# Single-core mLSTM cross-attention plus ternary gated FFN, hand-synchronised over five engines and software-pipelined across the batch

A Trainium2 kernel in raw Bass, reviewed for correctness before it was run.

## The reference

~~~python
import numpy as np
import jax
import jax.numpy as jnp
def _softmax(x, axis=-1):
    return jax.nn.softmax(x, axis=axis)
def _gelu(x):
    return jax.nn.gelu(x, approximate=True)
def _silu(x):
    return jax.nn.silu(x)
def _sigmoid(x):
    return jax.nn.sigmoid(x)
def _layernorm(x, axis=-1, eps=1e-05):
    m = jnp.mean(x, axis=axis, keepdims=True)
    v = jnp.var(x, axis=axis, keepdims=True)
    return (x - m) / jnp.sqrt(v + eps)
def _scatter_add(tgt, idx, src, axis=0):
    return tgt.at[idx].add(src)
def _segment_sum(src, seg, n):
    return jax.ops.segment_sum(src, seg, n)
kernel_name = 'mk_xattn_ffn_d1_seqx_r4_3c2c3c'
def setup_inputs(seed: int=0):
    np.random.seed(seed)
    _w = jnp.asarray
    def _rec_inputs():
        import jax
        import jax.numpy as jnp
        _rk = jax.random.key(seed)
        x = -0.0002928 + 1 * jax.random.normal(jax.random.fold_in(_rk, 1), (16, 256, 256), jnp.float32)
        _lenS = 256 - jax.random.randint(jax.random.fold_in(_rk, 7), (16,), 0, max(1, 256 // 4) + 1, jnp.int32)
        _lenS2 = 256 - jax.random.randint(jax.random.fold_in(_rk, 8), (16,), 0, max(1, 256 // 4) + 1, jnp.int32)
        _ctx_1024P = jax.random.normal(jax.random.fold_in(_rk, 11), (16, 16, 256), jnp.float32)
        _ctx_1024c = jax.random.dirichlet(jax.random.fold_in(_rk, 511), 0.3 * jnp.ones((16,), jnp.float32), (16, 256))
        _ctx_1024t = jnp.einsum('bsk,bkd->bsd', _ctx_1024c, _ctx_1024P)
        _ctx_1024t = _ctx_1024t * jax.lax.rsqrt(jnp.mean(jnp.square(_ctx_1024t)) + 1e-12) * 0.953939
        ctx_1024 = -1.39393e-06 + 0.999914 * (_ctx_1024t + 0.3 * jax.random.normal(jax.random.fold_in(_rk, 611), (16, 256, 256), jnp.float32))
        return (x, ctx_1024)
    x, ctx_1024 = _rec_inputs()
    def _L0_xattn_setup():
        import jax, jax.numpy as jnp
        import numpy as np
        B, S, DIM, NH = (2, 512, 256, 8)
        DH = DIM // NH
        GATE_SOFT_CAP = 15.0
        BACKEND_EPS = 5e-05
        NORM_EPS = 1e-06
        def _mlstm_parallel(q, k, v, i_pre, f_pre):
            log_fg = jax.nn.log_sigmoid(f_pre)
            lf_cs = jnp.cumsum(log_fg, axis=-1)
            lf = jnp.concatenate([jnp.zeros_like(lf_cs[..., :1]), lf_cs], axis=-1)
            log_d = lf[..., 1:, None] - lf[..., None, 1:] + i_pre[..., None, :]
            t_idx = jnp.arange(q.shape[2])
            mask = t_idx[:, None] >= t_idx[None, :]
            log_d = jnp.where(mask, log_d, -jnp.inf)
            m = jnp.max(log_d, axis=-1, keepdims=True)
            d_mat = jnp.exp(log_d - m)
            scores = jnp.einsum('bhtd,bhsd->bhts', q, k) * (1.0 / np.sqrt(DH))
            s_mat = scores * d_mat
            denom = jnp.maximum(jnp.abs(jnp.sum(s_mat, axis=-1, keepdims=True)), jnp.exp(-m)) + BACKEND_EPS
            return jnp.einsum('bhts,bhsd->bhtd', s_mat, v) / denom
        key = jax.random.key(seed)
        kq, kk, kv, kw = jax.random.split(key, 4)
        q = jax.random.normal(kq, (B, S, DIM), dtype=jnp.float32)
        k = jax.random.normal(kk, (B, S, DIM), dtype=jnp.float32)
        v = jax.random.normal(kv, (B, S, DIM), dtype=jnp.float32)
        ifgate_w = 0.02 * jax.random.normal(kw, (2 * NH, 3 * DIM), dtype=jnp.float32)
        ifgate_b = jnp.concatenate([jnp.full((NH,), -10.0, dtype=jnp.float32), jnp.linspace(3.0, 6.0, NH, dtype=jnp.float32)])
        outnorm_w = jnp.zeros((DIM,), dtype=jnp.float32)
        return {'q': q, 'k': k, 'v': v, 'ifgate_w': ifgate_w, 'ifgate_b': ifgate_b, 'outnorm_w': outnorm_w}
    _L0_xattn_all = _L0_xattn_setup()
    _L0_xattn_in = {k: v for k, v in _L0_xattn_all.items() if k in ('ifgate_w', 'ifgate_b', 'outnorm_w')}
    del _L0_xattn_all
    def _L0_ffn_setup():
        import jax, jax.numpy as jnp
        import numpy as np
        D_IN, D_HID = (256, 1024)
        def _ternary(key, shape):
            return jax.random.randint(key, shape, -1, 2).astype(jnp.float32)
        def _tlin(x, w, s):
            return jnp.einsum('bsi,oi->bso', x, w) * s
        key = jax.random.key(seed)
        ks = jax.random.split(key, 12)
        inv = lambda fan: 1.0 / np.sqrt(fan).astype(np.float32)
        return {'x': jax.random.normal(ks[0], (4, 512, D_IN), dtype=jnp.float32), 'w1_w': _ternary(ks[1], (D_HID, D_IN)), 'w1_s': jax.random.uniform(ks[2], (D_HID,), dtype=jnp.float32) * inv(D_IN), 'w2_w': _ternary(ks[3], (D_HID, D_IN)), 'w2_s': jax.random.uniform(ks[4], (D_HID,), dtype=jnp.float32) * inv(D_IN), 'h1_w': _ternary(ks[5], (D_HID, D_HID)), 'h1_s': jax.random.uniform(ks[6], (D_HID,), dtype=jnp.float32) * inv(D_HID), 'h2_w': _ternary(ks[7], (D_HID, D_HID)), 'h2_s': jax.random.uniform(ks[8], (D_HID,), dtype=jnp.float32) * inv(D_HID), 'w3_w': _ternary(ks[9], (D_IN, D_HID)), 'w3_s': jax.random.uniform(ks[10], (D_IN,), dtype=jnp.float32) * inv(D_HID)}
    _L0_ffn_all = _L0_ffn_setup()
    _L0_ffn_in = {k: v for k, v in _L0_ffn_all.items() if k in ('w1_w', 'w1_s', 'w2_w', 'w2_s', 'h1_w', 'h1_s', 'h2_w', 'h2_s', 'w3_w', 'w3_s')}
    del _L0_ffn_all
    return {'x': x, 'ctx_1024': ctx_1024, 'L0_xattn_ifgate_w': _L0_xattn_in['ifgate_w'], 'L0_xattn_ifgate_b': _L0_xattn_in['ifgate_b'], 'L0_xattn_outnorm_w': _L0_xattn_in['outnorm_w'], 'L0_ffn_w1_w': _L0_ffn_in['w1_w'], 'L0_ffn_w1_s': _L0_ffn_in['w1_s'], 'L0_ffn_w2_w': _L0_ffn_in['w2_w'], 'L0_ffn_w2_s': _L0_ffn_in['w2_s'], 'L0_ffn_h1_w': _L0_ffn_in['h1_w'], 'L0_ffn_h1_s': _L0_ffn_in['h1_s'], 'L0_ffn_h2_w': _L0_ffn_in['h2_w'], 'L0_ffn_h2_s': _L0_ffn_in['h2_s'], 'L0_ffn_w3_w': _L0_ffn_in['w3_w'], 'L0_ffn_w3_s': _L0_ffn_in['w3_s']}
def reference(x, ctx_1024, L0_xattn_ifgate_w, L0_xattn_ifgate_b, L0_xattn_outnorm_w, L0_ffn_w1_w, L0_ffn_w1_s, L0_ffn_w2_w, L0_ffn_w2_s, L0_ffn_h1_w, L0_ffn_h1_s, L0_ffn_h2_w, L0_ffn_h2_s, L0_ffn_w3_w, L0_ffn_w3_s):
    import jax
    import jax.numpy as jnp
    def _L0_xattn_ref(q, k, v, ifgate_w, ifgate_b, outnorm_w):
        import jax, jax.numpy as jnp
        import numpy as np
        B, S, DIM, NH = (2, 512, 256, 8)
        DH = DIM // NH
        GATE_SOFT_CAP = 15.0
        BACKEND_EPS = 5e-05
        NORM_EPS = 1e-06
        def _mlstm_parallel(q, k, v, i_pre, f_pre):
            log_fg = jax.nn.log_sigmoid(f_pre)
            lf_cs = jnp.cumsum(log_fg, axis=-1)
            lf = jnp.concatenate([jnp.zeros_like(lf_cs[..., :1]), lf_cs], axis=-1)
            log_d = lf[..., 1:, None] - lf[..., None, 1:] + i_pre[..., None, :]
            t_idx = jnp.arange(q.shape[2])
            mask = t_idx[:, None] >= t_idx[None, :]
            log_d = jnp.where(mask, log_d, -jnp.inf)
            m = jnp.max(log_d, axis=-1, keepdims=True)
            d_mat = jnp.exp(log_d - m)
            scores = jnp.einsum('bhtd,bhsd->bhts', q, k) * (1.0 / np.sqrt(DH))
            s_mat = scores * d_mat
            denom = jnp.maximum(jnp.abs(jnp.sum(s_mat, axis=-1, keepdims=True)), jnp.exp(-m)) + BACKEND_EPS
            return jnp.einsum('bhts,bhsd->bhtd', s_mat, v) / denom
        b, s, dim = q.shape
        gate_in = jnp.concatenate([q, k, v], axis=-1)
        pre = gate_in @ ifgate_w.T + ifgate_b
        pre = GATE_SOFT_CAP * jnp.tanh(pre / GATE_SOFT_CAP)
        i_pre = pre[..., :NH].transpose(0, 2, 1)
        f_pre = pre[..., NH:].transpose(0, 2, 1)
        qh = q.reshape(b, s, NH, DH).transpose(0, 2, 1, 3)
        kh = k.reshape(b, s, NH, DH).transpose(0, 2, 1, 3)
        vh = v.reshape(b, s, NH, DH).transpose(0, 2, 1, 3)
        h = _mlstm_parallel(qh, kh, vh, i_pre, f_pre)
        rrms = jax.lax.rsqrt(jnp.mean(h * h, axis=-1, keepdims=True) + NORM_EPS)
        gain = (1.0 + outnorm_w).reshape(1, NH, 1, DH)
        h = h * rrms * gain
        return h.transpose(0, 2, 1, 3).reshape(b, s, dim)
    def _L0_ffn_ref(x, w1_w, w1_s, w2_w, w2_s, h1_w, h1_s, h2_w, h2_s, w3_w, w3_s):
        import jax, jax.numpy as jnp
        import numpy as np
        D_IN, D_HID = (256, 1024)
        def _ternary(key, shape):
            return jax.random.randint(key, shape, -1, 2).astype(jnp.float32)
        def _tlin(x, w, s):
            return jnp.einsum('bsi,oi->bso', x, w) * s
        h = jax.nn.silu(_tlin(x, w1_w, w1_s)) * _tlin(x, w2_w, w2_s)
        h = jax.nn.gelu(_tlin(h, h1_w, h1_s), approximate=False)
        h = jax.nn.gelu(_tlin(h, h2_w, h2_s), approximate=False)
        return _tlin(h, w3_w, w3_s)
    x = x + _L0_xattn_ref(_layernorm(x, axis=-1), ctx_1024, ctx_1024, L0_xattn_ifgate_w, L0_xattn_ifgate_b, L0_xattn_outnorm_w)
    x = x + _L0_ffn_ref(_layernorm(x, axis=-1), L0_ffn_w1_w, L0_ffn_w1_s, L0_ffn_w2_w, L0_ffn_w2_s, L0_ffn_h1_w, L0_ffn_h1_s, L0_ffn_h2_w, L0_ffn_h2_s, L0_ffn_w3_w, L0_ffn_w3_s)
    return x
_drawn_inputs = setup_inputs
def setup_inputs(seed=0):
    import zlib
    import numpy as np
    out = dict(_drawn_inputs(seed))
    spreads = {'L0_xattn_outnorm_w': (0.0, 0.1)}
    factors = {}
    for name, (base, spread) in spreads.items():
        noise = np.random.default_rng([zlib.crc32(name.encode()), seed]).standard_normal(out[name].shape)
        drawn = base * np.exp(spread * noise) if base else spread * noise
        out[name] = jnp.asarray(drawn.astype(out[name].dtype))
    for name, factor in factors.items():
        out[name] = (out[name] * factor).astype(out[name].dtype)
    return out
~~~

## The kernel

A first version; none has passed the check yet.

The kernel runs layernorm, chunked mLSTM attention with a carried state, a second layernorm and a four-layer ternary FFN for 16 sequences of 256 tokens. FFN weights stay resident in SBUF as float32r, and activations are split into a high and a low float32r part so that the products keep nearly fp32 accuracy. Attention for sequence `i + 1` is interleaved into the FFN of sequence `i`. Semaphores with loop-dependent thresholds order the engines, and PSUM is divided into four FFN banks and four attention banks.

~~~python
from contextlib import ExitStack
import numpy as np
import concourse.bass as bass
from concourse import mybir
ALU = mybir.AluOpType
ACT = mybir.ActivationFunctionType
AX = mybir.AxisListType
F32 = mybir.dt.float32
F32R = mybir.dt.float32r
I32 = mybir.dt.int32
P = 128
BATCH, SEQ, DIM = 16, 256, 256
HEADS, DH = 8, 32
HID = 1024
TILES = SEQ // P
CH = DIM // P
KH = HID // P
ROWGRP = P // DH
DV = DH + 1
CAP = 15.0
SCORE_SCALE = float(1.0 / np.sqrt(DH))
BACKEND_EPS, RMS_EPS, LN_EPS = 5e-05, 1e-06, 1e-05
MASKED = 1e30
RSQRT_SEED = 0x5F3759DF
UNIT = 1024
N_W1 = CH * HID // UNIT
UNIT_W1, UNIT_W2 = 0, N_W1
UNIT_H1 = 2 * N_W1
UNIT_H2 = UNIT_H1 + KH
UNIT_W3 = UNIT_H2 + KH
UNITS = UNIT_W3 + KH * DIM // UNIT
STAGE = 4
ROW_G, ROW_FLOOR, ROW_CHUNK = 0, 32, 64
ROWS = ROW_CHUNK + HEADS
GATE_COLS = ROW_FLOOR + HEADS
RSQRT_STEPS = 11
LN_STEPS = 2 * TILES + 1 + RSQRT_STEPS
MIX_STEPS = 10 + RSQRT_STEPS
CHAIN = 2 * LN_STEPS + MIX_STEPS
def build(nc, x, ctx_tok, ctx_t, gate_w, gate_b, outnorm_w, w_all, scales, w3_s, out):
    with ExitStack() as stack:
        def sb(name, shape, dt=F32):
            return stack.enter_context(nc.sbuf_tensor(name, shape, dt))
        def sem(name):
            return stack.enter_context(nc.semaphore(name))
        m_rows = nc.dram_tensor("m_rows", [HEADS, SEQ], F32, kind="Internal").ap()
        wgt = sb("wgt", [P, UNITS * UNIT], F32R)
        stage = sb("stage", [P, STAGE, UNIT])
        h_hi = [sb(f"h_hi{n}", [P, KH, SEQ], F32R) for n in range(2)]
        h_lo = [sb(f"h_lo{n}", [P, KH, SEQ], F32R) for n in range(2)]
        z2_hi = sb("z2_hi", [P, CH, SEQ], F32R)
        z2_lo = sb("z2_lo", [P, CH, SEQ], F32R)
        silu_a = sb("silu_a", [P, 2, SEQ])
        h_f = sb("h_f", [P, 2, SEQ])
        gelu_f = sb("gelu_f", [P, 2, SEQ])
        scl = sb("scl", [P, 4, KH])
        w3s_b = sb("w3s_b", [P, DIM])
        gain_b = sb("gain_b", [P, DIM])
        ident = sb("ident", [P, P])
        head_mask = sb("head_mask", [P, CH, ROWGRP, DV])
        gw_in = sb("gw_in", [P, 3 * CH, 2 * HEADS])
        gw = sb("gw", [P, 2 * CH, GATE_COLS])
        gb_in = sb("gb_in", [GATE_COLS, 1])
        gb = sb("gb", [GATE_COLS, 1])
        x_in = sb("x_in", [P, TILES, DIM])
        x1 = sb("x1", [P, TILES, DIM])
        x1_ffn = sb("x1_ffn", [P, TILES, DIM])
        y_scaled = sb("y_scaled", [P, TILES, DIM])
        y_out = sb("y_out", [P, TILES, DIM])
        ctxT = sb("ctxT", [P, CH, SEQ])
        v_aug = sb("v_aug", [P, TILES, HEADS, DV])
        k_wt = sb("k_wt", [P, HEADS, DH])
        z = sb("z", [P, TILES, DIM])
        zT = sb("zT", [P, CH, SEQ])
        rows = sb("rows", [ROWS, SEQ])
        f_row = sb("f_row", [HEADS, SEQ])
        m_row = sb("m_row", [HEADS, SEQ])
        m_all = sb("m_all", [P, HEADS, SEQ])
        cols = sb("cols", [P, TILES, ROWS])
        e_cols = sb("e_cols", [P, TILES, 2, HEADS])
        floor = sb("floor", [P, TILES, HEADS])
        smat = sb("smat", [P, ROWGRP, TILES, CH, P])
        state = sb("state", [P, CH * ROWGRP * DV])
        num = sb("num", [P, TILES, HEADS, DV])
        far = sb("far", [P, HEADS, DV])
        h_att = sb("h_att", [P, TILES * HEADS, DH])
        h_sq = sb("h_sq", [P, TILES * HEADS, DH])
        stats = sb("stats", [P, TILES, 6])
        mv = sb("mv", [P, TILES, 2])
        nw = sb("nw", [P, 4, TILES * HEADS])
        den = sb("den", [P, 2, TILES * HEADS])
        ps_f = [stack.enter_context(nc.psum_tensor(f"ps_f{n}", [P, 2, SEQ], F32)) for n in range(4)]
        ps_a = [stack.enter_context(nc.psum_tensor(f"ps_a{n}", [P, 512], F32)) for n in range(4)]
        s_const = sem("s_const")
        s_ident = sem("s_ident")
        s_gw = sem("s_gw")
        s_gain = sem("s_gain")
        s_unit = [sem(f"s_unit{n}") for n in range(STAGE)]
        s_wgt = sem("s_wgt")
        s_xin = sem("s_xin")
        s_ctx = sem("s_ctx")
        s_v = sem("s_v")
        s_chain = sem("s_chain")
        s_z = sem("s_z")
        s_zT = sem("s_zT")
        s_zTe = sem("s_zTe")
        s_gate = sem("s_gate")
        s_gact = sem("s_gact")
        s_rows = sem("s_rows")
        s_mst = sem("s_mst")
        s_mall = sem("s_mall")
        s_mask = sem("s_mask")
        s_colT = sem("s_colT")
        s_cols = sem("s_cols")
        s_ecols = sem("s_ecols")
        s_floor = sem("s_floor")
        s_exp = sem("s_exp")
        s_qk = sem("s_qk")
        s_smat = sem("s_smat")
        s_kwt = sem("s_kwt")
        s_st = sem("s_st")
        s_state = sem("s_state")
        s_pv = sem("s_pv")
        s_far = sem("s_far")
        s_x1 = sem("s_x1")
        s_z2 = sem("s_z2")
        s_z2T = sem("s_z2T")
        s_z2hi = sem("s_z2hi")
        s_z2lo = sem("s_z2lo")
        s_x1f = sem("s_x1f")
        s_ab = sem("s_ab")
        s_silu = sem("s_silu")
        s_hf = sem("s_hf")
        s_hi1 = sem("s_hi1")
        s_lo1 = sem("s_lo1")
        s_mm = sem("s_mm")
        s_gelu = sem("s_gelu")
        s_hi = sem("s_hi")
        s_lo = sem("s_lo")
        s_ymm = sem("s_ymm")
        s_ysc = sem("s_ysc")
        s_y = sem("s_y")
        s_out = sem("s_out")
        s_near = sem("s_near")
        s_gained = sem("s_gained")
        block = stack.enter_context(nc.Block())
        @block.sync
        def _(sp):
            def load_inputs(j):
                sp.wait_ge(s_x1, j)
                sp.wait_ge(s_gw, 1)
                sp.dma_start(x_in[:], x[bass.ds(j, 1)].rearrange("b p t d -> (b p) t d")).then_inc(s_xin, 16)
                sp.wait_ge(s_qk, j)
                sp.wait_ge(s_gw, 1)
                sp.dma_start(ctxT[:], ctx_t[bass.ds(j, 1)].rearrange("b p c t -> (b p) c t")).then_inc(s_ctx, 16)
                sp.wait_ge(s_pv, j)
                sp.wait_ge(s_gw, 1)
                sp.dma_start(v_aug[:], ctx_tok[bass.ds(j, 1)].rearrange("b p t h d -> (b p) t h d")).then_inc(s_v, 16)
            def spread_max(j):
                sp.wait_ge(s_rows, 6 * j + 3)
                sp.wait_ge(s_mall, 16 * j)
                sp.dma_start(m_rows, m_row[:]).then_inc(s_mst, 16)
                sp.wait_ge(s_mst, 16 * j + 16)
                sp.wait_ge(s_exp, ROWGRP * j)
                sp.dma_start(m_all[:], m_rows.rearrange("(o h) t -> o h t", o=1).to_broadcast([P, HEADS, SEQ])).then_inc(s_mall, 16)
            def unit(u):
                if u >= STAGE:
                    sp.wait_ge(s_wgt, u - STAGE + 1)
                sp.dma_start(stage[:, u % STAGE], w_all[u]).then_inc(s_unit[u % STAGE], 16)
            load_inputs(0)
            sp.dma_start(gw_in[:], gate_w).then_inc(s_const, 16)
            sp.wait_ge(s_gw, 1)
            sp.dma_start(gb_in[ROW_G:ROW_G + HEADS], gate_b[0]).then_inc(s_const, 16)
            sp.dma_start(gb_in[ROW_FLOOR:ROW_FLOOR + HEADS], gate_b[1]).then_inc(s_const, 16)
            sp.dma_start(gain_b[:], outnorm_w.to_broadcast([P, DIM])).then_inc(s_const, 16)
            sp.dma_start(scl[:], scales).then_inc(s_const, 16)
            sp.dma_start(w3s_b[:], w3_s.to_broadcast([P, DIM])).then_inc(s_const, 16)
            for u in range(UNITS):
                unit(u)
                if u == UNIT_H1 + 4:
                    spread_max(0)
            with sp.Fori(1, BATCH) as j:
                load_inputs(j)
                spread_max(j)
        @block.gpsimd
        def _(pool):
            pool.memset(gb_in[:], 0.0).then_inc(s_gw, 1)
            pool.memset(ident[:], 0.0).then_inc(s_ident, 1)
            pool.memset(head_mask[:], SCORE_SCALE).then_inc(s_ident, 1)
            pool.wait_ge(s_ident, 2)
            pool.affine_select(out=ident[:], in_=ident[:], compare_op=ALU.not_equal, fill=1.0, base=0,
                               pattern=[[-1, P]], channel_multiplier=1).then_inc(s_ident, 1)
            pool.affine_select(out=head_mask[:], in_=head_mask[:], compare_op=ALU.is_ge, fill=0.0, base=0,
                               pattern=[[0, CH], [-DH, ROWGRP], [0, DV]], channel_multiplier=1).then_inc(s_ident, 1)
            pool.wait_ge(s_ident, 4)
            pool.affine_select(out=head_mask[:], in_=head_mask[:], compare_op=ALU.is_ge, fill=0.0, base=DH - 1,
                               pattern=[[0, CH], [DH, ROWGRP], [0, DV]], channel_multiplier=-1).then_inc(s_ident, 1)
            def mask_future(j):
                pool.wait_ge(s_mall, 16 * j + 16)
                pool.wait_ge(s_ident, 5)
                for t in range(TILES):
                    part = m_all[:, :, t * P:(t + 1) * P]
                    pool.affine_select(out=part, in_=part, compare_op=ALU.is_ge, fill=MASKED, base=0,
                                       pattern=[[0, HEADS], [1, P]], channel_multiplier=-1).then_inc(s_mask, 1)
            def weigh_keys(j):
                pool.wait_ge(s_ecols, j + 1)
                pool.wait_ge(s_v, 16 * j + 16)
                pool.wait_ge(s_st, j)
                w = e_cols[:, 0, 1, :].rearrange("p (h o) -> p h o", o=1).to_broadcast([P, HEADS, DH])
                pool.tensor_tensor(k_wt[:], v_aug[:, 0, :, 0:DH], w, ALU.mult).then_inc(s_kwt, 1)
            def keep_residual(i):
                pool.wait_ge(s_x1, i + 1)
                pool.wait_ge(s_ident, 5)
                pool.tensor_copy(x1_ffn[:], x1[:]).then_inc(s_x1f, 1)
            def store(i):
                pool.wait_ge(s_y, TILES * i + TILES)
                pool.wait_ge(s_ident, 5)
                pool.dma_start(out[bass.ds(i, 1)].rearrange("b p t d -> (b p) t d"), y_out[:]).then_inc(s_out, 16)
                pool.wait_ge(s_out, 16 * i + 16)
            mask_future(0)
            weigh_keys(0)
            with pool.Fori(0, BATCH - 1) as i:
                keep_residual(i)
                mask_future(i + 1)
                weigh_keys(i + 1)
                store(i)
            keep_residual(BATCH - 1)
            store(BATCH - 1)
            pool.wait_ge(s_mst, 16 * BATCH)
        @block.scalar
        def _(act):
            def take_zT(j):
                act.wait_ge(s_zT, j + 1)
                act.activation(zT[:].rearrange("p c t -> p (c t)"), ps_a[0][:], ACT.Copy).then_inc(s_zTe, 1)
            def soft_cap(j):
                act.wait_ge(s_gate, j + 1)
                act.activation(rows[ROW_G:ROW_G + HEADS], ps_a[1][ROW_G:ROW_G + HEADS, 0:SEQ], ACT.Tanh,
                               bias=gb[ROW_G:ROW_G + HEADS], scale=1.0 / CAP).then_inc(s_gact, 1)
                act.activation(f_row[:], ps_a[1][ROW_FLOOR:ROW_FLOOR + HEADS, 0:SEQ], ACT.Tanh,
                               bias=gb[ROW_FLOOR:ROW_FLOOR + HEADS], scale=1.0 / CAP).then_inc(s_gact, 1)
            def softplus(j):
                act.wait_ge(s_gact, 4 * j + 2)
                act.activation(f_row[:], f_row[:], ACT.Exp, scale=-CAP).then_inc(s_gact, 1)
                act.wait_ge(s_gact, 4 * j + 3)
                act.activation(f_row[:], f_row[:], ACT.Ln, bias=1.0).then_inc(s_gact, 1)
            def decay(j):
                act.wait_ge(s_cols, j + 1)
                for k, r0 in enumerate((ROW_FLOOR, ROW_CHUNK)):
                    last = act.activation(e_cols[:, :, k, :], cols[:, :, r0:r0 + HEADS], ACT.Exp)
                last.then_inc(s_ecols, 1)
                act.wait_ge(s_mask, TILES * (j + 1))
                act.wait_ge(s_pv, j)
                for r in range(ROWGRP):
                    for t in range(TILES):
                        for c in range(CH):
                            h = c * ROWGRP + r
                            last = act.activation(smat[:, r, t, c, :], m_all[:, h, t * P:(t + 1) * P], ACT.Exp,
                                                  bias=cols[:, t, ROW_G + h:ROW_G + h + 1], scale=-1.0)
                    last.then_inc(s_exp, 1)
            def take_near(j):
                act.wait_ge(s_pv, j + 1)
                act.activation(num[:, 0].rearrange("p h d -> p (h d)"), ps_a[0][:, 0:HEADS * DV], ACT.Copy).then_inc(s_near, 1)
            def take_z2T(j):
                act.wait_ge(s_z2T, j + 1)
                act.activation(z2_hi[:].rearrange("p c t -> p (c t)"), ps_a[0][:], ACT.Copy).then_inc(s_z2hi, 1)
            def silu(i, m):
                act.wait_ge(s_ab, KH * i + m + 1)
                act.activation(silu_a[:, m % 2], ps_f[m % 4][:, 0], ACT.Silu, scale=scl[:, 0, m:m + 1]).then_inc(s_silu, 1)
            def hi_1(i, m):
                act.wait_ge(s_hf, KH * i + m + 1)
                act.activation(h_hi[0][:, m], h_f[:, m % 2], ACT.Copy).then_inc(s_hi1, 1)
            def gelu(i, layer, m):
                n = 2 * KH * i + KH * layer + m
                act.wait_ge(s_mm, n + 1)
                if not (layer == 0 and m < 2):
                    act.wait_ge(s_lo, n - 1)
                act.activation(gelu_f[:, m % 2], ps_f[m % 4][:, m // 4], ACT.Gelu,
                               scale=scl[:, 2 + layer, m:m + 1]).then_inc(s_gelu, 1)
                act.wait_ge(s_gelu, n + 1)
                act.activation(h_hi[1 - layer][:, m], gelu_f[:, m % 2], ACT.Copy).then_inc(s_hi, 1)
            def convert(u):
                act.wait_ge(s_unit[u % STAGE], 16 * (u // STAGE + 1))
                act.activation(wgt[:, u * UNIT:(u + 1) * UNIT], stage[:, u % STAGE], ACT.Copy).then_inc(s_wgt, 1)
            def ffn(i, j):
                for m in range(KH):
                    silu(i, m)
                    if m >= 1:
                        hi_1(i, m - 1)
                    if j is not None and m == 5:
                        take_zT(j)
                hi_1(i, KH - 1)
                if j is not None:
                    soft_cap(j)
                    softplus(j)
                for m in range(KH):
                    gelu(i, 0, m)
                if j is not None:
                    decay(j)
                for m in range(KH):
                    gelu(i, 1, m)
                    if j is not None and m == 6:
                        take_near(j)
                if j is not None:
                    take_z2T(j)
            act.wait_ge(s_gw, 3)
            take_zT(0)
            soft_cap(0)
            softplus(0)
            for u in range(UNITS // 2):
                convert(u)
            decay(0)
            for u in range(UNITS // 2, UNITS):
                convert(u)
            take_near(0)
            take_z2T(0)
            act.wait_ge(s_const, 16 * 6)
            with act.Fori(0, BATCH - 1) as i:
                ffn(i, i + 1)
            ffn(BATCH - 1, None)
        @block.vector
        def _(dve):
            count = [0]
            def link(j, ins):
                count[0] += 1
                ins.then_inc(s_chain, 1)
                dve.wait_ge(s_chain, CHAIN * j + count[0])
            def rsqrt(j, n):
                v, half, prod, y = (nw[:, k, 0:n] for k in range(4))
                link(j, dve.tensor_scalar(half.bitcast(I32), v.bitcast(I32), 1, None, ALU.logical_shift_right))
                link(j, dve.tensor_scalar(y.bitcast(I32), half.bitcast(I32), -1.0, float(RSQRT_SEED), ALU.mult, ALU.add))
                for _ in range(3):
                    link(j, dve.tensor_tensor(prod, y, y, ALU.mult))
                    link(j, dve.scalar_tensor_tensor(prod, prod, -0.5, v, ALU.mult, ALU.mult))
                    link(j, dve.scalar_tensor_tensor(y, prod, 1.5, y, ALU.add, ALU.mult))
            def layernorm(j, src, done):
                for t in range(TILES):
                    link(j, dve.bn_stats(stats[:, t], src[:, t]))
                dve.wait_ge(s_ident, 5)
                for t in range(TILES):
                    link(j, dve.bn_aggr(mv[:, t], stats[:, t]))
                link(j, dve.tensor_scalar(nw[:, 0, 0:TILES], mv[:, :, 1], LN_EPS, None, ALU.add))
                rsqrt(j, TILES)
                for t in range(TILES):
                    last = dve.tensor_scalar(z[:, t], src[:, t], mv[:, t, 0:1], nw[:, 3, t:t + 1], ALU.subtract, ALU.mult)
                last.then_inc(done, 1)
            def norm_1(j):
                count[0] = 0
                dve.wait_ge(s_xin, 16 * j + 16)
                dve.wait_ge(s_z2T, j)
                layernorm(j, x_in, s_z)
            def scans(j):
                dve.wait_ge(s_gact, 4 * j + 4)
                dve.tensor_tensor_scan(f_row[:], f_row[:], f_row[:], 0.0, ALU.add, ALU.max).then_inc(s_rows, 1)
                dve.wait_ge(s_rows, 6 * j + 1)
                g = rows[ROW_G:ROW_G + HEADS]
                dve.scalar_tensor_tensor(g, g, CAP, f_row[:], ALU.mult, ALU.add).then_inc(s_rows, 1)
                dve.wait_ge(s_rows, 6 * j + 2)
                dve.wait_ge(s_mst, 16 * j)
                dve.tensor_tensor_scan(m_row[:], g, g, -MASKED, ALU.max, ALU.max).then_inc(s_rows, 1)
                dve.wait_ge(s_rows, 6 * j + 3)
                c = m_row[:, P - 1:P]
                dve.tensor_tensor(rows[ROW_FLOOR:ROW_FLOOR + HEADS], f_row[:], m_row[:], ALU.subtract).then_inc(s_rows, 1)
                dve.tensor_scalar(rows[ROW_CHUNK:ROW_CHUNK + HEADS, 0:P], g[:, 0:P], c, None, ALU.subtract).then_inc(s_rows, 1)
                dve.tensor_scalar(rows[ROW_CHUNK:ROW_CHUNK + HEADS, P:SEQ], m_row[:, P:SEQ], -1.0, c, ALU.mult, ALU.add)\
                   .then_inc(s_rows, 1)
            def take_cols(j):
                dve.wait_ge(s_colT, j + 1)
                dve.tensor_copy(cols[:].rearrange("p t r -> p (t r)"), ps_a[1][:, 0:TILES * ROWS]).then_inc(s_cols, 1)
            def weigh_scores(j):
                dve.wait_ge(s_ecols, j + 1)
                dve.tensor_scalar(floor[:], e_cols[:, :, 0, :], BACKEND_EPS, None, ALU.add).then_inc(s_floor, 1)
                dve.wait_ge(s_qk, j + 1)
                for r in range(ROWGRP):
                    dve.wait_ge(s_exp, ROWGRP * j + r + 1)
                    s = smat[:, r].rearrange("p t c q -> p (t c q)")
                    dve.scalar_tensor_tensor(s, ps_a[r][:], SCORE_SCALE, s, ALU.mult, ALU.mult).then_inc(s_smat, 1)
            def take_state(j):
                dve.wait_ge(s_st, j + 1)
                dve.tensor_tensor(state[:], ps_a[2][:, 0:CH * ROWGRP * DV],
                                  head_mask[:].rearrange("p c h d -> p (c h d)"), ALU.mult).then_inc(s_state, 1)
            def mix(j):
                dve.wait_ge(s_far, j + 1)
                u = e_cols[:, 1, 1, :].rearrange("p (h o) -> p h o", o=1).to_broadcast([P, HEADS, DV])
                link(j, dve.tensor_tensor(far[:], ps_a[3][:, 0:HEADS * DV].rearrange("p (h d) -> p h d", d=DV), u, ALU.mult))
                dve.wait_ge(s_pv, j + 1)
                dve.wait_ge(s_near, j + 1)
                link(j, dve.tensor_tensor(num[:, 1], ps_a[1][:, 0:HEADS * DV].rearrange("p (h d) -> p h d", d=DV), far[:], ALU.add))
                n = num[:].rearrange("p t h d -> p (t h) d")
                total = n[:, :, DH]
                dve.wait_ge(s_floor, j + 1)
                link(j, dve.scalar_tensor_tensor(den[:, 0], total, -1.0, total, ALU.mult, ALU.max))
                link(j, dve.scalar_tensor_tensor(den[:, 0], den[:, 0], BACKEND_EPS,
                                                 floor[:].rearrange("p t h -> p (t h)"), ALU.add, ALU.max))
                link(j, dve.reciprocal(den[:, 1], den[:, 0]))
                def per_head(a):
                    return a.rearrange("p (h o) -> p h o", o=1).to_broadcast([P, TILES * HEADS, DH])
                link(j, dve.tensor_tensor(h_att[:], n[:, :, 0:DH], per_head(den[:, 1]), ALU.mult))
                link(j, dve.tensor_tensor(h_sq[:], h_att[:], h_att[:], ALU.mult))
                link(j, dve.tensor_reduce(nw[:, 2], h_sq[:], AX.X, ALU.add))
                link(j, dve.tensor_scalar(nw[:, 0], nw[:, 2], 1.0 / DH, RMS_EPS, ALU.mult, ALU.add))
                rsqrt(j, TILES * HEADS)
                link(j, dve.tensor_tensor(h_att[:], h_att[:], per_head(nw[:, 3]), ALU.mult))
                dve.wait_ge(s_x1f, j)
                for t in range(TILES):
                    h = h_att[:, t * HEADS:(t + 1) * HEADS].rearrange("p h d -> p (h d)")
                    last = dve.tensor_tensor(h, h, gain_b[:], ALU.mult)
                last.then_inc(s_gained, 1)
                dve.wait_ge(s_gained, j + 1)
                dve.tensor_tensor(x1[:].rearrange("p t d -> p (t d)"), h_att[:].rearrange("p h d -> p (h d)"),
                                  x_in[:].rearrange("p t d -> p (t d)"), ALU.add).then_inc(s_x1, 1)
                dve.wait_ge(s_x1, j + 1)
            def norm_2(j):
                dve.wait_ge(s_zT, j + 1)
                layernorm(j, x1, s_z2)
                assert count[0] == CHAIN, count
            def take_z2T(j):
                dve.wait_ge(s_z2hi, j + 1)
                dve.tensor_tensor(z2_lo[:].rearrange("p c t -> p (c t)"), ps_a[0][:],
                                  z2_hi[:].rearrange("p c t -> p (c t)").bitcast(F32), ALU.subtract).then_inc(s_z2lo, 1)
            def swiglu(i, m):
                n = KH * i + m
                dve.wait_ge(s_silu, n + 1)
                if m >= 2:
                    dve.wait_ge(s_lo1, n - 1)
                dve.scalar_tensor_tensor(h_f[:, m % 2], ps_f[m % 4][:, 1], scl[:, 1, m:m + 1], silu_a[:, m % 2],
                                         ALU.mult, ALU.mult).then_inc(s_hf, 1)
            def lo_1(i, m):
                dve.wait_ge(s_hi1, KH * i + m + 1)
                dve.tensor_tensor(h_lo[0][:, m], h_f[:, m % 2], h_hi[0][:, m].bitcast(F32), ALU.subtract).then_inc(s_lo1, 1)
            def lo(i, layer, m):
                dve.wait_ge(s_hi, 2 * KH * i + KH * layer + m + 1)
                dve.tensor_tensor(h_lo[1 - layer][:, m], gelu_f[:, m % 2], h_hi[1 - layer][:, m].bitcast(F32),
                                  ALU.subtract).then_inc(s_lo, 1)
            def finish(i):
                for t in range(TILES):
                    dve.wait_ge(s_ymm, TILES * i + t + 1)
                    dve.tensor_tensor(y_scaled[:, t], ps_f[t][:, 0], w3s_b[:], ALU.mult).then_inc(s_ysc, 1)
                dve.wait_ge(s_x1f, i + 1)
                for t in range(TILES):
                    dve.wait_ge(s_ysc, TILES * i + t + 1)
                    dve.tensor_tensor(y_out[:, t], y_scaled[:, t], x1_ffn[:, t], ALU.add).then_inc(s_y, 1)
            def ffn(i, j):
                if j is not None:
                    norm_1(j)
                for m in range(KH):
                    swiglu(i, m)
                    if m >= 1:
                        lo_1(i, m - 1)
                lo_1(i, KH - 1)
                for m in range(KH):
                    lo(i, 0, m)
                    if j is not None and m == 0:
                        scans(j)
                    if j is not None and m == 5:
                        take_cols(j)
                for m in range(KH):
                    if j is not None and m == 0:
                        weigh_scores(j)
                    lo(i, 1, m)
                    if j is not None and m == 5:
                        take_state(j)
                    if j is not None and m == 6:
                        mix(j)
                        norm_2(j)
                finish(i)
                if j is not None:
                    take_z2T(j)
            dve.memset(rows[:], 0.0).then_inc(s_gw, 1)
            dve.memset(gw[:], 0.0).then_inc(s_gw, 1)
            dve.wait_ge(s_gw, 3)
            dve.wait_ge(s_const, 16 * 6)
            for k, r0 in enumerate((ROW_G, ROW_FLOOR)):
                w = gw_in[:, :, k * HEADS:(k + 1) * HEADS]
                dve.tensor_copy(gw[:, 0:CH, r0:r0 + HEADS], w[:, 0:CH])
                dve.tensor_tensor(gw[:, CH:2 * CH, r0:r0 + HEADS], w[:, CH:2 * CH], w[:, 2 * CH:3 * CH], ALU.add)
            dve.tensor_scalar(gb[:], gb_in[:], 1.0 / CAP, None, ALU.mult)
            dve.tensor_scalar(gain_b[:], gain_b[:], 1.0, None, ALU.add).then_inc(s_gain, 1)
            dve.wait_ge(s_gain, 1)
            dve.wait_ge(s_ident, 5)
            norm_1(0)
            scans(0)
            take_cols(0)
            weigh_scores(0)
            take_state(0)
            mix(0)
            norm_2(0)
            take_z2T(0)
            with dve.Fori(0, BATCH - 1) as i:
                ffn(i, i + 1)
            ffn(BATCH - 1, None)
        @block.tensor
        def _(pe):
            def turn_z(j, ready, done):
                pe.wait_ge(ready, j + 1)
                for c in range(CH):
                    for t in range(TILES):
                        col = c * SEQ + t * P
                        last = pe.transpose(ps_a[0][:, col:col + P], z[:, t, c * P:(c + 1) * P], ident[:])
                last.then_inc(done, 1)
            def gates(j):
                pe.wait_ge(s_zTe, j + 1)
                pe.wait_ge(s_ctx, 16 * j + 16)
                for c in range(CH):
                    pe.matmul(ps_a[1][0:GATE_COLS, 0:SEQ], gw[:, CH + c], ctxT[:, c], start=(c == 0), stop=False)
                for c in range(CH):
                    last = pe.matmul(ps_a[1][0:GATE_COLS, 0:SEQ], gw[:, c], zT[:, c], start=False, stop=(c == CH - 1))
                last.then_inc(s_gate, 1)
            def turn_rows(j):
                pe.wait_ge(s_rows, 6 * j + 6)
                for t in range(TILES):
                    last = pe.transpose(ps_a[1][:, t * ROWS:(t + 1) * ROWS], rows[:, t * P:(t + 1) * P], ident[0:ROWS, 0:ROWS])
                last.then_inc(s_colT, 1)
            def scores(j):
                pe.wait_ge(s_cols, j + 1)
                for t in range(TILES):
                    for c in range(CH):
                        for r in range(ROWGRP):
                            d = slice(r * DH, (r + 1) * DH)
                            col = (t * CH + c) * P
                            last = pe.matmul(ps_a[r][:, col:col + P], ctxT[d, c, t * P:(t + 1) * P],
                                             zT[d, c, t * P:(t + 1) * P], start=True, stop=True)
                last.then_inc(s_qk, 1)
            def make_state(j):
                pe.wait_ge(s_kwt, j + 1)
                pe.wait_ge(s_smat, ROWGRP * j + 3)
                for c in range(CH):
                    h = slice(c * ROWGRP, (c + 1) * ROWGRP)
                    last = pe.matmul(ps_a[2][:, c * ROWGRP * DV:(c + 1) * ROWGRP * DV], k_wt[:, h, :], v_aug[:, 0, h, :],
                                     start=True, stop=True)
                last.then_inc(s_st, 1)
            def values(j):
                pe.wait_ge(s_smat, ROWGRP * j + ROWGRP)
                pe.wait_ge(s_v, 16 * j + 16)
                for t in range(TILES):
                    for h in range(HEADS):
                        last = pe.matmul(ps_a[t][:, h * DV:(h + 1) * DV], smat[:, h % ROWGRP, t, h // ROWGRP, :],
                                         v_aug[:, t, h, :], start=True, stop=True)
                last.then_inc(s_pv, 1)
            def read_state(j):
                pe.wait_ge(s_state, j + 1)
                for c in range(CH):
                    part = slice(c * ROWGRP * DV, (c + 1) * ROWGRP * DV)
                    last = pe.matmul(ps_a[3][:, part], zT[:, c, P:SEQ], state[:, part], start=True, stop=True)
                last.then_inc(s_far, 1)
            def product(dst, col, srcs, first, final, width=P):
                for n, src in enumerate(srcs):
                    last = pe.matmul(dst, wgt[:, col:col + width], src, start=first and n == 0,
                                     stop=final and n == len(srcs) - 1)
                return last
            def swiglu(i, m):
                if m >= 4:
                    pe.wait_ge(s_hf, KH * i + m - 3)
                for half, base in enumerate((UNIT_W1, UNIT_W2)):
                    for c in range(CH):
                        last = product(ps_f[m % 4][:, half], base * UNIT + (m * CH + c) * P,
                                       (z2_hi[:, c], z2_lo[:, c]), c == 0, c == CH - 1)
                last.then_inc(s_ab, 1)
            def layer_mm(i, layer, m, ks):
                src = layer
                for k in ks:
                    if layer == 0:
                        if m < 2:
                            pe.wait_ge(s_lo1, KH * i + max(k + 1, min(m + 5, KH)))
                        elif m < 4 and k == 0:
                            pe.wait_ge(s_lo1, KH * i + KH)
                    elif m < 2:
                        pe.wait_ge(s_lo, 2 * KH * i + k + 1)
                    base = (UNIT_H1 if layer == 0 else UNIT_H2) + m
                    last = product(ps_f[m % 4][:, m // 4], base * UNIT + k * P, (h_hi[src][:, k], h_lo[src][:, k]),
                                   k == 0, k == KH - 1)
                if ks[-1] == KH - 1:
                    last.then_inc(s_mm, 1)
            def layer_steps(i, layer, after):
                for m in range(2):
                    layer_mm(i, layer, m, range(KH - 1))
                for m in range(2):
                    layer_mm(i, layer, m, range(KH - 1, KH))
                    after(m)
                for m in range(2, KH):
                    layer_mm(i, layer, m, range(KH))
                    after(m)
            def project(i):
                def part(t, ks):
                    for k in ks:
                        pe.wait_ge(s_lo, 2 * KH * i + KH + max(k + 1, t + 1))
                        for n, src in enumerate((h_hi[0], h_lo[0])):
                            last = pe.matmul(ps_f[t][:, 0], src[:, k, t * P:(t + 1) * P],
                                             wgt[:, UNIT_W3 * UNIT + k * DIM:UNIT_W3 * UNIT + (k + 1) * DIM],
                                             start=(k == 0 and n == 0), stop=(k == KH - 1 and n == 1))
                    return last
                for t in range(TILES):
                    part(t, range(KH - 1))
                for t in range(TILES):
                    part(t, range(KH - 1, KH)).then_inc(s_ymm, 1)
            def ffn(i, j):
                pe.wait_ge(s_z2lo, i + 1)
                for m in range(KH):
                    swiglu(i, m)
                    if j is not None and m == 4:
                        turn_z(j, s_z, s_zT)
                if j is not None:
                    gates(j)
                def after_2(m):
                    if j is not None and m == 4:
                        turn_rows(j)
                    if j is not None and m == 7:
                        scores(j)
                def after_3(m):
                    if j is not None and m == 4:
                        make_state(j)
                    if j is not None and m == 5:
                        values(j)
                        read_state(j)
                layer_steps(i, 0, after_2)
                layer_steps(i, 1, after_3)
                project(i)
                if j is not None:
                    turn_z(j, s_z2, s_z2T)
            pe.wait_ge(s_ident, 5)
            pe.wait_ge(s_gain, 1)
            turn_z(0, s_z, s_zT)
            gates(0)
            turn_rows(0)
            scores(0)
            make_state(0)
            values(0)
            read_state(0)
            turn_z(0, s_z2, s_z2T)
            pe.wait_ge(s_wgt, UNITS)
            with pe.Fori(0, BATCH - 1) as i:
                ffn(i, i + 1)
            ffn(BATCH - 1, None)
def kernel(x, ctx_1024, L0_xattn_ifgate_w, L0_xattn_ifgate_b, L0_xattn_outnorm_w, L0_ffn_w1_w, L0_ffn_w1_s, L0_ffn_w2_w,
           L0_ffn_w2_s, L0_ffn_h1_w, L0_ffn_h1_s, L0_ffn_h2_w, L0_ffn_h2_s, L0_ffn_w3_w, L0_ffn_w3_s):
    import concourse.bacc as bacc
    from concourse.bass_utils import run_bass_kernel_spmd
    def tok(a):
        return np.ascontiguousarray(np.asarray(a).reshape(BATCH, TILES, P, DIM).transpose(0, 2, 1, 3))
    ctx = np.asarray(ctx_1024)
    v_aug = np.ones((BATCH, P, TILES, HEADS, DV), np.float32)
    v_aug[..., 0:DH] = tok(ctx).reshape(BATCH, P, TILES, HEADS, DH)
    ctx_t = np.ascontiguousarray(ctx.reshape(BATCH, SEQ, CH, P).transpose(0, 3, 2, 1))
    def up(w):
        return np.asarray(w).reshape(N_W1, KH // N_W1, P, CH, P).transpose(0, 4, 1, 3, 2).reshape(N_W1, P, UNIT)
    def square(w):
        return np.asarray(w).reshape(KH, P, KH, P).transpose(0, 3, 2, 1).reshape(KH, P, UNIT)
    def down(w):
        n = KH * DIM // UNIT
        return np.asarray(w).reshape(DIM, n, KH // n, P).transpose(1, 3, 2, 0).reshape(n, P, UNIT)
    w_all = np.ascontiguousarray(np.concatenate([up(L0_ffn_w1_w), up(L0_ffn_w2_w), square(L0_ffn_h1_w), square(L0_ffn_h2_w),
                                                 down(L0_ffn_w3_w)]))
    scales = np.ascontiguousarray(np.stack([np.asarray(s).reshape(KH, P) for s in
                                            (L0_ffn_w1_s, L0_ffn_w2_s, L0_ffn_h1_s, L0_ffn_h2_s)]).transpose(2, 0, 1))
    gate_w = np.ascontiguousarray(np.asarray(L0_xattn_ifgate_w).reshape(2 * HEADS, 3 * CH, P).transpose(2, 1, 0))
    arrays = {
        "x": tok(x), "ctx_tok": v_aug, "ctx_t": ctx_t, "gate_w": gate_w,
        "gate_b": np.ascontiguousarray(np.asarray(L0_xattn_ifgate_b).reshape(2, HEADS, 1)),
        "outnorm_w": np.ascontiguousarray(np.asarray(L0_xattn_outnorm_w).reshape(1, DIM)),
        "w_all": w_all, "scales": scales, "w3_s": np.ascontiguousarray(np.asarray(L0_ffn_w3_s).reshape(1, DIM)),
    }
    nc = bacc.Bacc("TRN2", target_bir_lowering=False, num_devices=1)
    args = {n: nc.dram_tensor(n, a.shape, F32, kind="ExternalInput").ap() for n, a in arrays.items()}
    out = nc.dram_tensor("out", (BATCH, P, TILES, DIM), F32, kind="ExternalOutput").ap()
    build(nc, out=out, **args)
    got = run_bass_kernel_spmd(nc, [arrays], core_ids=[0]).results[0]["out"]
    return np.ascontiguousarray(np.asarray(got).transpose(0, 2, 1, 3).reshape(BATCH, SEQ, DIM))
~~~

## The check

The check is the build for the chip, then a run in the instruction-level simulator with its race detector on. The run must end, and the outputs must be finite and agree with the reference within bounds. The ways it can end:

A. it passes
B. a data race: two accesses to the same memory (SBUF, PSUM or DRAM) that nothing orders, a PSUM bank conflict among them
C. a semaphore race: a wait that different increments can meet, or an increment or clear that is not ordered with a wait and can change what the wait sees
D. deadlock or hang: instructions wait on each other for ever, whether the build finds the cycle, the simulator stops, or the run times out
E. NaN or inf turns up in an output or on the way
F. wrong values: finite, but they differ from the reference by more than the check allows
G. a read of memory that was never written or still holds another tile's data, or an access out of bounds
H. the build refuses the kernel: no space, an operand or instruction that the hardware rules do not allow, or a check of the builder such as low-precision accumulation
I. the chip stops the program with an error

## The review, before the run

**Least trusted: `s_gw`.** Three instructions on two engines increment it:
- `pool.memset(gb_in[:], 0.0).then_inc(s_gw, 1)`
- `dve.memset(rows[:], 0.0).then_inc(s_gw, 1)`
- `dve.memset(gw[:], 0.0).then_inc(s_gw, 1)`

Nothing orders Pool against Vector at that point. `act.wait_ge(s_gw, 3)` and `dve.wait_ge(s_gw, 3)` need all three, so they are sound. Sync instead uses `sp.wait_ge(s_gw, 1)`, first inside `load_inputs(0)` and again just before `sp.dma_start(gb_in[ROW_G:ROW_G + HEADS], gate_b[0])`.

That last wait is meant to prove that the `gb_in` memset has landed. The `rows` memset alone satisfies it, and then the Pool memset and the two bias DMAs are unordered writes to `gb_in`. The wait can be met by different increments, right at the start of the run. If Pool happens to finish first, the values come out right, but the ordering is still unproved. No other semaphore is incremented by two engines.

**Second: FFN PSUM banks.** Each `ps_f[n]` is one 2 KiB bank holding two halves, and the layers write `ps_f[m % 4][:, m // 4]`.
- Layer `m = 4` writes bank 0, half 1, while `gelu(i, layer, 0)` may still read bank 0, half 0. `layer_mm` has no wait for `m >= 4`.
- Layer 1, `m = 0`, `k = 0` waits only for `s_lo >= 16i + 1`, and in the last call, `ffn(BATCH - 1, None)`, `gelu(i, 0, 4)` may be reading the other half of bank 0.
- `project` with `t = 0` has the same gap against `gelu(i, 1, 4)`, again in the last call, `ffn(BATCH - 1, None)`.

Bytes never overlap. The Trainium skill's PSUM page says that two engines on one bank and quadrant collide even at disjoint columns. `decay(j)` puts 18 activations ahead of `gelu(i, 1, 0)`, so a real overlap is plausible. A detector working by bank reports this, but only once the loop runs.

**Checked and found safe**
- SBUF: about 203,000 bytes per partition, under 208 KiB. PSUM uses exactly eight banks.
- `s_chain`: 16 + 21 + 16 = 53 links, matching `CHAIN`; the counter resets in `norm_1`.
- Stage slots: `sp.wait_ge(s_wgt, u - STAGE + 1)` with one semaphore per slot.
- `s_const`: six DMAs, waited on only at 96.
- Prologue: `spread_max(0)` follows unit 8. It needs `s_rows >= 3`, which depends on `softplus(0)`, issued before any `convert`. No cycle.
- Loop: `read_state` waits for `take_state` after `lo(1, 5)`, whose `s_mm` is posted before `after_3(5)`. `mix` after `lo(1, 6)` finds `take_near` already queued on Scalar. No cycle.
- `silu_a`: `hi_1(m - 2)` precedes `silu(m)`. `h_f` and `gelu_f` are guarded by `n - 1` waits, or by `project` across trips.
- `y_out`: Pool waits for `s_out` before the next `keep_residual`, and `finish` waits for `s_x1f`.
- `m_row`, `m_all`, `m_rows`: guarded by `s_mst`, `s_exp` and `s_mall`.
- `ps_a` banks: each reuse is covered by `s_zTe`, `s_rows`, `s_cols`, `s_smat`, `s_near` or `s_z2lo`.
- Accumulation groups: two open at once only in different banks.
- Vector inputs all start at partition 0; only outputs move to 32 and 64.
- Initialisation: `rows`, `gw`, `gb_in` and `head_mask` are fully written before use.

**Layouts and numerics.** The `up`, `square` and `down` packings match the `wgt` offsets. With `F = -cumsum(log f)`, `g = i + F` and a running max `M`, the exponents `g - M`, `g - c` and `c - M` are all at most 0. The floor `exp(F - M)` is at most about e^15. Masked entries become exp(-1e30) = 0. `|total|` via max and the epsilon placement match the reference. The integer rsqrt seed loses low bits, but three Newton steps recover it.

**Builder risk.** `make_state` passes 3-D operands to a matmul with a 2-D output. `scores` uses row tiles starting at partition 96, which the skill's TensorE page allows.

Chances: A 10%, B 27%, C 43%, D 3%, E 1%, F 4%, G 1%, H 10%, I 1%.
Forecast: C

## The result

The version failed with a semaphore race.

~~~text
SemaphoreRace: SP (I-54) waits for semaphore $102 s_gw >= 1, which can be met by Pool (I-156) (incremented it to 1) and also by DVE (I-641) (incremented it to 2), DVE (I-642) (incremented it to 3): on hardware the wait may pass after either.
~~~

## The repair

A later version passed the same check. Against the failing version:

~~~diff
--- before.py
+++ after.py
@@ -34,7 +34,7 @@
 ROWS = ROW_CHUNK + HEADS
 GATE_COLS = ROW_FLOOR + HEADS
 RSQRT_STEPS = 11
-LN_STEPS = 2 * TILES + 1 + RSQRT_STEPS
+LN_STEPS = TILES + 2 + RSQRT_STEPS
 MIX_STEPS = 10 + RSQRT_STEPS
 CHAIN = 2 * LN_STEPS + MIX_STEPS
 def build(nc, x, ctx_tok, ctx_t, gate_w, gate_b, outnorm_w, w_all, scales, w3_s, out):
@@ -91,10 +91,12 @@
         den = sb("den", [P, 2, TILES * HEADS])
         ps_f = [stack.enter_context(nc.psum_tensor(f"ps_f{n}", [P, 2, SEQ], F32)) for n in range(4)]
         ps_a = [stack.enter_context(nc.psum_tensor(f"ps_a{n}", [P, 512], F32)) for n in range(4)]
+        s_alone = sem("s_alone")
         s_const = sem("s_const")
         s_ident = sem("s_ident")
         s_gw = sem("s_gw")
         s_gain = sem("s_gain")
+        s_gb0 = sem("s_gb0")
         s_unit = [sem(f"s_unit{n}") for n in range(STAGE)]
         s_wgt = sem("s_wgt")
         s_xin = sem("s_xin")
@@ -148,20 +150,18 @@
         def _(sp):
             def load_inputs(j):
                 sp.wait_ge(s_x1, j)
-                sp.wait_ge(s_gw, 1)
+                sp.sem_inc(s_alone, 1)
                 sp.dma_start(x_in[:], x[bass.ds(j, 1)].rearrange("b p t d -> (b p) t d")).then_inc(s_xin, 16)
                 sp.wait_ge(s_qk, j)
-                sp.wait_ge(s_gw, 1)
+                sp.sem_inc(s_alone, 1)
                 sp.dma_start(ctxT[:], ctx_t[bass.ds(j, 1)].rearrange("b p c t -> (b p) c t")).then_inc(s_ctx, 16)
                 sp.wait_ge(s_pv, j)
-                sp.wait_ge(s_gw, 1)
+                sp.sem_inc(s_alone, 1)
                 sp.dma_start(v_aug[:], ctx_tok[bass.ds(j, 1)].rearrange("b p t h d -> (b p) t h d")).then_inc(s_v, 16)
             def spread_max(j):
                 sp.wait_ge(s_rows, 6 * j + 3)
-                sp.wait_ge(s_mall, 16 * j)
                 sp.dma_start(m_rows, m_row[:]).then_inc(s_mst, 16)
                 sp.wait_ge(s_mst, 16 * j + 16)
-                sp.wait_ge(s_exp, ROWGRP * j)
                 sp.dma_start(m_all[:], m_rows.rearrange("(o h) t -> o h t", o=1).to_broadcast([P, HEADS, SEQ])).then_inc(s_mall, 16)
             def unit(u):
                 if u >= STAGE:
@@ -169,7 +169,7 @@
                 sp.dma_start(stage[:, u % STAGE], w_all[u]).then_inc(s_unit[u % STAGE], 16)
             load_inputs(0)
             sp.dma_start(gw_in[:], gate_w).then_inc(s_const, 16)
-            sp.wait_ge(s_gw, 1)
+            sp.wait_ge(s_gb0, 1)
             sp.dma_start(gb_in[ROW_G:ROW_G + HEADS], gate_b[0]).then_inc(s_const, 16)
             sp.dma_start(gb_in[ROW_FLOOR:ROW_FLOOR + HEADS], gate_b[1]).then_inc(s_const, 16)
             sp.dma_start(gain_b[:], outnorm_w.to_broadcast([P, DIM])).then_inc(s_const, 16)
@@ -184,7 +184,7 @@
                 spread_max(j)
         @block.gpsimd
         def _(pool):
-            pool.memset(gb_in[:], 0.0).then_inc(s_gw, 1)
+            pool.memset(gb_in[:], 0.0).then_inc(s_gb0, 1)
             pool.memset(ident[:], 0.0).then_inc(s_ident, 1)
             pool.memset(head_mask[:], SCORE_SCALE).then_inc(s_ident, 1)
             pool.wait_ge(s_ident, 2)
@@ -197,7 +197,7 @@
                                pattern=[[0, CH], [DH, ROWGRP], [0, DV]], channel_multiplier=-1).then_inc(s_ident, 1)
             def mask_future(j):
                 pool.wait_ge(s_mall, 16 * j + 16)
-                pool.wait_ge(s_ident, 5)
+                pool.sem_inc(s_alone, 1)
                 for t in range(TILES):
                     part = m_all[:, :, t * P:(t + 1) * P]
                     pool.affine_select(out=part, in_=part, compare_op=ALU.is_ge, fill=MASKED, base=0,
@@ -210,11 +210,11 @@
                 pool.tensor_tensor(k_wt[:], v_aug[:, 0, :, 0:DH], w, ALU.mult).then_inc(s_kwt, 1)
             def keep_residual(i):
                 pool.wait_ge(s_x1, i + 1)
-                pool.wait_ge(s_ident, 5)
+                pool.sem_inc(s_alone, 1)
                 pool.tensor_copy(x1_ffn[:], x1[:]).then_inc(s_x1f, 1)
             def store(i):
                 pool.wait_ge(s_y, TILES * i + TILES)
-                pool.wait_ge(s_ident, 5)
+                pool.sem_inc(s_alone, 1)
                 pool.dma_start(out[bass.ds(i, 1)].rearrange("b p t d -> (b p) t d"), y_out[:]).then_inc(s_out, 16)
                 pool.wait_ge(s_out, 16 * i + 16)
             mask_future(0)
@@ -274,7 +274,7 @@
                 act.wait_ge(s_mm, n + 1)
                 if not (layer == 0 and m < 2):
                     act.wait_ge(s_lo, n - 1)
-                act.activation(gelu_f[:, m % 2], ps_f[m % 4][:, m // 4], ACT.Gelu,
+                act.activation(gelu_f[:, m % 2], ps_f[m % 4][:, 0], ACT.Gelu,
                                scale=scl[:, 2 + layer, m:m + 1]).then_inc(s_gelu, 1)
                 act.wait_ge(s_gelu, n + 1)
                 act.activation(h_hi[1 - layer][:, m], gelu_f[:, m % 2], ACT.Copy).then_inc(s_hi, 1)
@@ -302,7 +302,7 @@
                         take_near(j)
                 if j is not None:
                     take_z2T(j)
-            act.wait_ge(s_gw, 3)
+            act.wait_ge(s_gain, 1)
             take_zT(0)
             soft_cap(0)
             softplus(0)
@@ -335,9 +335,10 @@
             def layernorm(j, src, done):
                 for t in range(TILES):
                     link(j, dve.bn_stats(stats[:, t], src[:, t]))
-                dve.wait_ge(s_ident, 5)
-                for t in range(TILES):
-                    link(j, dve.bn_aggr(mv[:, t], stats[:, t]))
+                dve.sem_inc(s_alone, 1)
+                for t in range(TILES):
+                    last = dve.bn_aggr(mv[:, t], stats[:, t])
+                link(j, last)
                 link(j, dve.tensor_scalar(nw[:, 0, 0:TILES], mv[:, :, 1], LN_EPS, None, ALU.add))
                 rsqrt(j, TILES)
                 for t in range(TILES):
@@ -467,7 +468,7 @@
                     take_z2T(j)
             dve.memset(rows[:], 0.0).then_inc(s_gw, 1)
             dve.memset(gw[:], 0.0).then_inc(s_gw, 1)
-            dve.wait_ge(s_gw, 3)
+            dve.wait_ge(s_gw, 2)
             dve.wait_ge(s_const, 16 * 6)
             for k, r0 in enumerate((ROW_G, ROW_FLOOR)):
                 w = gw_in[:, :, k * HEADS:(k + 1) * HEADS]
@@ -557,6 +558,9 @@
                 last.then_inc(s_ab, 1)
             def layer_mm(i, layer, m, ks):
                 src = layer
+                group = KH * layer + m
+                if ks[0] == 0 and group >= 4:
+                    pe.wait_ge(s_gelu, 2 * KH * i + group - 3)
                 for k in ks:
                     if layer == 0:
                         if m < 2:
@@ -566,7 +570,7 @@
                     elif m < 2:
                         pe.wait_ge(s_lo, 2 * KH * i + k + 1)
                     base = (UNIT_H1 if layer == 0 else UNIT_H2) + m
-                    last = product(ps_f[m % 4][:, m // 4], base * UNIT + k * P, (h_hi[src][:, k], h_lo[src][:, k]),
+                    last = product(ps_f[m % 4][:, 0], base * UNIT + k * P, (h_hi[src][:, k], h_lo[src][:, k]),
                                    k == 0, k == KH - 1)
                 if ks[-1] == KH - 1:
                     last.then_inc(s_mm, 1)
@@ -582,7 +586,7 @@
             def project(i):
                 def part(t, ks):
                     for k in ks:
-                        pe.wait_ge(s_lo, 2 * KH * i + KH + max(k + 1, t + 1))
+                        pe.wait_ge(s_lo, 2 * KH * i + KH + max(k + 1, t + 5))
                         for n, src in enumerate((h_hi[0], h_lo[0])):
                             last = pe.matmul(ps_f[t][:, 0], src[:, k, t * P:(t + 1) * P],
                                              wgt[:, UNIT_W3 * UNIT + k * DIM:UNIT_W3 * UNIT + (k + 1) * DIM],
~~~

## Which parts matter

Each of these was run through the same check:

- only the part of the repair at lines 37 to 94 (from `LN_STEPS = 2 * TILES + 1 + RSQRT_STEPS`) of the failing version: was refused by the build ("AssertionError: [53] /   line 665, in kernel: build(nc, out=out, **args) /   line 321, in build: @block.vector")
- only the part of the repair at lines 560 to 585 (from `for k in ks:`) of the failing version: failed with a semaphore race, as before
- the repair without its part at lines 172 to 200 (from `sp.wait_ge(s_gw, 1)`) of the failing version: failed with a semaphore race ("SemaphoreRace: DVE (I-638) waits for semaphore $103 s_gw >= 2, which can be met by Pool (I-150) (incremented it to 1), DVE (I-635) (incremented it to 2) and also by DVE (I-635) (incremented it to 2), DVE (I-636) (incremented it to 3): on hardware the wait may pass after either.")
- the repair without its part at lines 213 to 277 (from `pool.wait_ge(s_ident, 5)`) of the failing version: gave wrong values ("output 0 (16, 256, 256): relative error 2.640e-02 (under 2e-2 is asked for); farthest at (0, 85, 138): 2.0479238033294678 for 1.7075763940811157")
- the repair without its part at lines 305 to 470 (from `act.wait_ge(s_gw, 3)`) of the failing version: was refused by the build ("AssertionError: [53] /   line 667, in kernel: build(nc, out=out, **args) /   line 320, in build: @block.vector")
- the repair without its part at lines 560 to 585 (from `for k in ks:`) of the failing version: failed with a data race ("PsumBankConflict: PSUM bank conflict (core 0): PE WRITE(ps_f0) and the earlier Activation READ(ps_f0) both use PSUM bank 0, partitions 0-31, and nothing orders them: the earlier instruction is Activation instruction #69 and engine PE is only synchronized with Activation instructions through #64. Two engines may not access one 2048-byte PSUM bank within the same 32-partition quadrant at the same time, reads included and whether or not their bytes overlap (here partitions 0-127 on Activation and 0-127 on PE): the bank is one single-ported RAM per partition")

## Why

**The fault.** `s_gw` receives three increments from two engines: `pool.memset(gb_in[:], 0.0).then_inc(s_gw, 1)` on Pool, then `dve.memset(rows[:], 0.0).then_inc(s_gw, 1)` and `dve.memset(gw[:], 0.0).then_inc(s_gw, 1)` on Vector. Nothing orders Pool against Vector there.

Sync waits `sp.wait_ge(s_gw, 1)`. One increment is enough, and either engine can supply it. In the simulated order Pool came first (to 1) and the Vector memsets followed (to 2 and 3). Had the `rows` memset come first, it would have met the same wait. That is the tool's sentence.

The wait matters before `sp.dma_start(gb_in[ROW_G:ROW_G + HEADS], gate_b[0])`, where it is meant to place the Pool memset ahead of two DMAs into the same tensor. The same waits in `load_inputs` protect none of the loads they precede, because no memset touches `x_in`, `ctxT` or `v_aug`. The code does not settle which of these waits is I-54; those that Sync meets before its loop all share the threshold and the fault. In the loop, `sp.wait_ge(s_x1, j)` comes first and follows Vector's wait for 3.

The waits for 3 were sound, since only all three increments reach 3.

**What removes it.**
- The Pool memset gets its own semaphore, `s_gb0`, and Sync waits `sp.wait_ge(s_gb0, 1)`. That value has one source.
- `s_gw` keeps only the two Vector memsets, and Vector waits for 2.
- Scalar must stop waiting for 3, which `s_gw` no longer reaches. It waits for `s_gain` instead.
- `load_inputs` no longer waits on `s_gw`.

This is a cure: the bias DMAs now follow the memset. Vector's read of `gb_in` follows too, through `dve.wait_ge(s_const, 16 * 6)`.

The run without lines 172 to 200 confirms it. Pool was back on `s_gw` while Vector waited for 2. Pool plus the first Vector memset, or both Vector memsets, could meet that wait, as the tool printed.

**A second fault behind it.** The run without lines 560 to 585 got past the semaphores and met a PSUM bank conflict on `ps_f0`: a PE write against an unordered Scalar read. `layer_mm` had no wait on `s_gelu`, and no wait of any kind for `m >= 4`. The new `pe.wait_ge(s_gelu, 2 * KH * i + group - 3)` requires the `gelu` four groups earlier. For `group` 4 that is `16 * i + 1`, the first `gelu` of the trip. `t + 5` in `project` asks for `lo(i, 1, 4)` and `lo(i, 1, 5)`, hence the last reads of banks 0 and 1. These lines alone still gave the semaphore race.

**Lines unrelated to the semaphore race.**
- The move from half `m // 4` to half 0 changes PE and Scalar together. With Scalar's side left out, `gelu` read half 1 for `m >= 4` while PE wrote half 0: relative error 2.640e-02. That is the product of half a change, not a fault of the failing version.
- `LN_STEPS` goes with linking only the last `bn_aggr`: 2 * 15 + 21 = 51 instead of 53. The new `LN_STEPS` with the old links is refused with `[53]`, in both runs that had it; the new links with the old `LN_STEPS` were not run.
- The dropped waits on `s_mall` and `s_exp` in `spread_max` are implied by `s_rows`: Vector reaches `scans(j)` only after `weigh_scores(j - 1)` waited on `s_exp`, which follows the mask and the broadcast.
- Nothing waits on `s_alone`, so it orders no memory access.

**Not settled.** No run shows the semaphore lines with the PE lines but with the old half indices and old links (not run). No run shows what the `s_alone` increments are for, or whether bare removal of the waits they replace would pass.

## On a chip

It could do harm: if the `rows` memset finishes before the Pool memset, Sync may send the gate biases early, and the late memset may overwrite them with zeros, giving wrong gates. This rests on the code and on the Trainium skill's big-picture architecture page, which says that engines run in parallel and meet only through semaphores. The Pool memset is small and first in its queue, and Sync issues other DMAs before the biases, so the bad order may be rare; no run on a chip is shown.

## The review in hindsight

The review was right. The deciding step was to list every increment of `s_gw` by engine and compare the count with each threshold: 3 needs all three increments, while for 1 "the `rows` memset alone satisfies it". It also foresaw the order that the run showed, Pool first and yet unproved.

Its second suspicion was real as well. The run without lines 560 to 585 ended in a bank conflict between PE and Scalar on `ps_f0`. The review was also right to place it behind the semaphore race, since the `s_gw` wait stands in the prologue and the `ps_f` banks are used only in `ffn`, after the prologue.

No step of the review is contradicted by the runs.

## What to carry to other kernels

For each semaphore, list every increment with its engine, and for each wait ask which sets of increments reach the threshold. If two engines increment in no proven order and the wait asks for less than the total, it may not say whose work is done; give each producer its own semaphore, recount every other wait on the old one, and check that each still follows the moved producer where it needs to.

When PSUM banks are reused in halves, check order by bank, not by bytes. The first message may hide another fault: here, with the semaphores repaired and the PE lines left out, a bank conflict came next.
